# A change to a kernel

A Trainium2 kernel in raw Bass. Each change is traced through the code before it is run; then its result is given, and at the end why.

## The inputs

From the reference program:

~~~python
kernel_name = 'mk_adj_resnorm_d1_adj_r2_a13a8f'
_drawn_inputs = setup_inputs
def setup_inputs(seed: int=0):
    np.random.seed(seed)
    _w = jnp.asarray
    def _rec_inputs():
        import jax
        import jax.numpy as jnp
        _gk = jax.random.key(seed)
        x = -0.0001538 + 1 * jax.random.normal(jax.random.fold_in(_gk, 1), (128, 128, 384), jnp.float32)
        _a = jax.random.bernoulli(jax.random.fold_in(_gk, 2), 0.0625, (128, 128, 128))
        _a = jnp.logical_or(_a, jnp.swapaxes(_a, -1, -2))
        _a = jnp.logical_or(_a, jnp.eye(128, dtype=bool))
        _af = _a.astype(jnp.float32)
        _af = _af * jax.random.uniform(jax.random.fold_in(_gk, 3), (128, 128, 128), jnp.float32, 0.05, 4.42607)
        adj = _af
        return (x, adj)
    x, adj = _rec_inputs()
    def _L0_gnn_setup():
        import jax, jax.numpy as jnp
        import numpy as np
        NUM_HEADS = 12
        HIDDEN = 384
        HEAD = HIDDEN // NUM_HEADS
        SCALE = HIDDEN ** (-0.5)
        key = jax.random.key(seed)
        ks = jax.random.split(key, 8)
        B, N = (16, 256)
        std = HIDDEN ** (-0.5)
        return {'x': jax.random.normal(ks[0], (B, N, HIDDEN), dtype=jnp.float32), 'encoding_bias': jax.random.normal(ks[1], (B, N, N), dtype=jnp.float32), 'Wq': jax.random.normal(ks[2], (HIDDEN, HIDDEN), dtype=jnp.float32) * std, 'Wk': jax.random.normal(ks[3], (HIDDEN, HIDDEN), dtype=jnp.float32) * std, 'Wv': jax.random.normal(ks[4], (HIDDEN, HIDDEN), dtype=jnp.float32) * std, 'bv': jax.random.normal(ks[5], (HIDDEN,), dtype=jnp.float32) * 0.01, 'Wo': jax.random.normal(ks[6], (HIDDEN, HIDDEN), dtype=jnp.float32) * std, 'bo': jax.random.normal(ks[7], (HIDDEN,), dtype=jnp.float32) * 0.01}
    _L0_gnn_all = _L0_gnn_setup()
    _L0_gnn_in = {k: v for k, v in _L0_gnn_all.items() if k in ('Wq', 'Wk', 'Wv', 'bv', 'Wo', 'bo')}
    del _L0_gnn_all
    return {'x': x, 'adj': adj, 'L0_gnn_Wq': _L0_gnn_in['Wq'], 'L0_gnn_Wk': _L0_gnn_in['Wk'], 'L0_gnn_Wv': _L0_gnn_in['Wv'], 'L0_gnn_bv': _L0_gnn_in['bv'], 'L0_gnn_Wo': _L0_gnn_in['Wo'], 'L0_gnn_bo': _L0_gnn_in['bo']}
def setup_inputs(seed=0):
    import zlib
    import numpy as np
    out = dict(_drawn_inputs(seed))
    spreads = {}
    factors = {'L0_gnn_bv': 5.273, 'L0_gnn_bo': 5.82}
    for name, (base, spread) in spreads.items():
        noise = np.random.default_rng([zlib.crc32(name.encode()), seed]).standard_normal(out[name].shape)
        drawn = base * np.exp(spread * noise) if base else spread * noise
        out[name] = jnp.asarray(drawn.astype(out[name].dtype))
    for name, factor in factors.items():
        out[name] = (out[name] * factor).astype(out[name].dtype)
    return out
~~~

## The kernel

This version passes the check below. Parts that the changes do not touch are left out, as marked.

~~~python
import concourse.bass as bass
from concourse import mybir
from contextlib import ExitStack
BATCH, N, HIDDEN, HEADS = 128, 128, 384, 12
HEAD = HIDDEN // HEADS
P = 128
CHUNKS = HIDDEN // P
ROWS = P // HEAD
QUAD = 4
QUADS = BATCH // QUAD
TOK = QUAD * N
QK = 2 * CHUNKS
HALF = HEADS // 2
SCALE = float(HIDDEN) ** -0.5
EPS = 1e-5
# ... lines 16 to 22 stand in the diff
PAIR = 2 * N
PAIR_QUADS = (QUADS - 1,)
LAST = QUADS - 1
TAIL = BATCH - 10
def pair_blocks(n):
# ... lines 28 to 33 stand in the diff
    ACT = mybir.ActivationFunctionType
    ALU = mybir.AluOpType
    AX = mybir.AxisListType
    ctx = ExitStack()
    with ctx:
        def sb(name, shape, dt=f32):
            return ctx.enter_context(nc.sbuf_tensor(name, shape, dt))
        def bank(name):
            return ctx.enter_context(nc.psum_tensor(name, [P, 512], f32))
        def sem(name):
            return ctx.enter_context(nc.semaphore(name))
        x_sb = [sb(f"x_sb{p}", [P, QUAD, HIDDEN]) for p in range(2)]
        adj_sb = [sb(f"adj_sb{p}", [P, QUAD, N]) for p in range(2)]
        xT_raw = sb("xT_raw", [P, CHUNKS, TOK])
        xT_hi = [sb(f"xT_hi{p}", [P, CHUNKS, TOK], f32r) for p in range(2)]
        xT_lo = [sb(f"xT_lo{p}", [P, CHUNKS, TOK], f32r) for p in range(2)]
        qkT = [sb(f"qkT{p}", [P, QK, TOK]) for p in range(2)]
        v_sb = [sb(f"v_sb{p}", [P, QUAD, HIDDEN]) for p in range(2)]
        neg_a = [sb(f"neg_a{p}", [P, HEADS, N]) for p in range(2)]
        neg_max = [sb(f"neg_max{p}", [P, HEADS]) for p in range(2)]
        row_sum = [sb(f"row_sum{p}", [P, HEADS]) for p in range(2)]
        probs = [sb(f"probs{p}", [P, HEADS, N]) for p in range(2)]
        fold = sb("fold", [P, HEADS, N // 2])
        neg_sum = sb("neg_sum", [P, HEADS])
# ... lines 58 to 64 stand in the diff
        stats = sb("stats", [P, 6])
        mean_var = sb("mean_var", [P, 2])
        var_eps = sb("var_eps", [P, 1])
        minus_half = sb("minus_half", [P, 1])
        inv_std = sb("inv_std", [P, 1])
        out_sb = sb("out_sb", [P, QUAD, HIDDEN])
        w_raw = sb("w_raw", [P, CHUNKS, 4 * HIDDEN])
        w_hi = sb("w_hi", [P, CHUNKS, 4 * HIDDEN], f32r)
        w_lo = sb("w_lo", [P, CHUNKS, 4 * HIDDEN], f32r)
# ... lines 74 to 80 stand in the diff
        b_loaded = sem("b_loaded")
        xT_loaded = sem("xT_loaded")
        x_loaded = [sem(f"x_loaded{p}") for p in range(2)]
        adj_loaded = [sem(f"adj_loaded{p}") for p in range(2)]
        out_stored = [sem(f"out_stored{b}") for b in range(QUAD)]
        ident_steps = sem("ident_steps")
        w_hi_done = sem("w_hi_done")
        w_lo_done = sem("w_lo_done")
        xT_hi_done = sem("xT_hi_done")
        xT_lo_done = sem("xT_lo_done")
        qk_psum = sem("qk_psum")
        qk_done = sem("qk_done")
        v_psum = sem("v_psum")
        v_done = sem("v_done")
        scores_psum = sem("scores_psum")
        neg_a_done = sem("neg_a_done")
        exp_done = sem("exp_done")
        fold_done = sem("fold_done")
        mask_steps = sem("mask_steps")
        scale_done = sem("scale_done")
        probs_done = sem("probs_done")
        pT_psum = sem("pT_psum")
        pT_done = sem("pT_done")
        oT_psum = sem("oT_psum")
        oT_hi_done = sem("oT_hi_done")
        oT_lo_done = sem("oT_lo_done")
        y_psum = sem("y_psum")
        y_read = sem("y_read")
        ln_steps = sem("ln_steps")
        inv_std_done = sem("inv_std_done")
        out_done = sem("out_done")
        xb_done = sem("xb_done")
        block = ctx.enter_context(nc.Block())
        @block.sync
        def _(sp):
            for b in range(QUAD):
                sp.sem_inc(out_stored[b], 16)
            def load_x(q):
                sp.dma_start(x_sb[q % 2][:, :, :], x[bass.ds(QUAD * q, QUAD), :, :]
                             .rearrange("b n f -> n b f")).then_inc(x_loaded[q % 2], 16)
            def load_adj(q):
                sp.dma_start(adj_sb[q % 2][:, :, :], adj[bass.ds(QUAD * q, QUAD), :, :]
                             .rearrange("b n m -> n b m")).then_inc(adj_loaded[q % 2], 16)
            def load_xT(q):
                sp.dma_start(xT_raw[:, :, :], xT[bass.ds(q, 1), :, :, :]
                             .rearrange("q p c t -> p (q c) t")).then_inc(xT_loaded, 16)
            load_xT(0)
            for i, w in enumerate((wq_t, wk_t, wv_t, wo_t)):
                sp.dma_start(w_raw[:, :, i * HIDDEN:(i + 1) * HIDDEN],
                             w.rearrange("(c p) o -> p c o", p=P)).then_inc(w_loaded[i], 16)
            for vec, tile in ((bv, bv_sb), (bo, bo_sb)):
                sp.dma_start(tile[:, :], vec.rearrange("(a f) -> a f", a=1).broadcast_to([P, HIDDEN]))\
                  .then_inc(b_loaded, 16)
            load_adj(0)
            load_adj(1)
            sp.wait_ge(xT_lo_done, CHUNKS)
            load_xT(1)
            load_x(0)
            load_x(1)
            sp.wait_ge(xT_lo_done, 2 * CHUNKS)
# ... lines 141 to 147 stand in the diff
                    sp.dma_start(out[bass.ds(QUAD * q + b, 1), :, :].rearrange("b n f -> n (b f)"),
                                 out_sb[:, b, :]).then_inc(out_stored[b], 16)
                    if b == 1 and q + 2 < QUADS:
                        sp.wait_ge(neg_a_done, 16 * q + 16)
                        load_adj(q + 2)
                if q + 2 < QUADS:
                    load_x(q + 2)
            for b in range(QUAD):
                sp.wait_ge(out_stored[b], 16 * (QUADS + 1))
        @block.tensor
        def _(pe):
            def split_product(dst, stat_hi, stat_lo, mov_hi, mov_lo):
                for c in range(CHUNKS):
                    nc.tensor.matmul(dst, stat_hi(c), mov_hi(c), start=(c == 0), stop=False)
                    nc.tensor.matmul(dst, stat_hi(c), mov_lo(c), start=False, stop=False)
                    last = nc.tensor.matmul(dst, stat_lo(c), mov_hi(c), start=False, stop=(c == CHUNKS - 1))
                return last
            def project_qk(q, n, turn):
                p = q % 2
                if q not in PAIR_QUADS:
                    split_product(turn_bank[turn][:, :],
                                  lambda c: w_hi[:, c, n * P:(n + 1) * P], lambda c: w_lo[:, c, n * P:(n + 1) * P],
                                  lambda c: xT_hi[p][:, c, :], lambda c: xT_lo[p][:, c, :]).then_inc(qk_psum, 1)
                    return
                tok = pair_tokens(n)
                for i, k in enumerate(pair_blocks(n)):
                    last = split_product(turn_bank[turn][:, i * PAIR:(i + 1) * PAIR],
                                         lambda c: w_hi[:, c, k * P:(k + 1) * P],
                                         lambda c: w_lo[:, c, k * P:(k + 1) * P],
                                         lambda c: xT_hi[p][:, c, tok], lambda c: xT_lo[p][:, c, tok])
                last.then_inc(qk_psum, 1)
            def project_v(t, turn):
                p, tok = (t // QUAD) % 2, slice((t % QUAD) * N, (t % QUAD + 1) * N)
                split_product(turn_bank[turn][:, 0:HIDDEN],
                              lambda c: xT_hi[p][:, c, tok], lambda c: xT_lo[p][:, c, tok],
                              lambda c: w_hi[:, c, 2 * HIDDEN:3 * HIDDEN],
                              lambda c: w_lo[:, c, 2 * HIDDEN:3 * HIDDEN]).then_inc(v_psum, 1)
            def scores(t):
                p, tok = (t // QUAD) % 2, slice((t % QUAD) * N, (t % QUAD + 1) * N)
                if t > 0:
                    pe.wait_ge(neg_a_done, 4 * t)
# ... lines 189 to 195 stand in the diff
            def transpose_probs(t, pair):
                pe.wait_ge(probs_done, 2 * t + pair + 1)
                for r in range(2):
                    trio = 2 * pair + r
                    if pair == 1:
                        pe.wait_ge(pT_done, 4 * t + r + 1)
                    for c in range(CHUNKS):
                        last = nc.tensor.transpose(pT_bank[r][:, c * N:(c + 1) * N],
                                                   probs[t % 2][:, 3 * trio + c, :], ident[:, :])
                    last.then_inc(pT_psum, 1)
            def attend(t):
                p, b = (t // QUAD) % 2, t % QUAD
                pe.wait_ge(v_done, t + 1)
# ... lines 209 to 295 stand in the diff
                attend(t + 2)
# ... lines 297 to 356 stand in the diff
                project_out(t + 9)
            pe.wait_ge(ident_steps, 2)
            for _ in range(WARM_UP):
                nc.tensor.transpose(turn_bank[0][:, 0:P], ident[:, :], ident[:, :])
            pe.wait_ge(xT_lo_done, CHUNKS)
            for k in range(QK):
                if k <= CHUNKS:
                    pe.wait_ge(w_lo_done, k + 1)
                if k >= 2:
                    pe.wait_ge(qk_done, k - 1)
                project_qk(0, k, k % 2)
            pe.wait_ge(qk_done, QK)
            scores(0)
            pe.wait_ge(w_lo_done, len(W_PARTS))
            project_v(0, 0)
            project_v(1, 1)
            scores(1)
            pe.wait_ge(xT_lo_done, 2 * CHUNKS)
            pe.wait_ge(v_done, 2)
            project_qk(1, 0, 1)
            project_qk(1, 1, 0)
            pe.wait_ge(qk_done, QK + 1)
            project_qk(1, 2, 1)
            transpose_probs(0, 0)
            transpose_probs(0, 1)
            pe.wait_ge(qk_done, QK + 2)
            for q in range(LAST - 2):
                first_half(q)
                second_half(q)
            first_half(LAST - 2)
            last_graphs()
        @block.scalar
        def _(act):
            def keep_xT_hi(q, c):
                act.wait_ge(xT_loaded, 16 * q + 16)
                nc.scalar.activation(xT_hi[q % 2][:, c, :], xT_raw[:, c, :], ACT.Copy).then_inc(xT_hi_done, 1)
            def keep_w_hi(part):
                cols, factor = W_PARTS[part]
                act.wait_ge(w_loaded[cols.start // HIDDEN], 16)
                nc.scalar.activation(w_hi[:, :, cols], w_raw[:, :, cols], ACT.Copy, scale=factor)\
                    .then_inc(w_hi_done, 1)
            def keep_qk(q, n, turn):
                act.wait_ge(qk_psum, QK * q + n + 1)
                if q not in PAIR_QUADS:
                    nc.scalar.activation(qkT[q % 2][:, n, :], turn_bank[turn][:, :], ACT.Copy)\
                        .then_inc(qk_done, 1)
                    return
                blocks = pair_blocks(n)
                nc.scalar.activation(qkT[q % 2][:, blocks[0]:blocks[1] + 1, pair_tokens(n)],
                                     turn_bank[turn][:, :].rearrange("p (k n) -> p k n", k=2), ACT.Copy)\
                    .then_inc(qk_done, 1)
            def exp_trio(t, trio):
                act.wait_ge(neg_a_done, 4 * t + trio + 1)
                for u in range(CHUNKS * trio, CHUNKS * (trio + 1)):
                    last = nc.scalar.activation(probs[t % 2][:, u, :], neg_a[t % 2][:, u, :], ACT.Exp,
                                                bias=neg_max[t % 2][:, u:u + 1], scale=-1.0,
                                                accum_out=row_sum[t % 2][:, u:u + 1])
# ... lines 414 to 439 stand in the diff
                if more2:
# ... lines 441 to 449 stand in the diff
                    keep_qk(LAST, 4, turn)
                if more2:
                    exp_trio(t + 2, 2)
# ... lines 453 to 458 stand in the diff
                    act.wait_ge(v_psum, t + 4)
# ... lines 460 to 468 stand in the diff
                    keep_qk(LAST, 2, turn)
                if t == TAIL + 4:
                    keep_qk(LAST, 3, turn)
                if t == TAIL + 5:
                    keep_qk(LAST, 5, turn)
                if b == 1 and has_after:
                    keep_xT_hi(q + 2, 2)
            for c in range(CHUNKS):
                keep_xT_hi(0, c)
            for part in range(4):
                keep_w_hi(part)
            for k in range(QK):
                keep_qk(0, k, k % 2)
                if k < 2:
                    keep_w_hi(4 + k)
                if k >= CHUNKS:
                    keep_xT_hi(1, k - CHUNKS)
            for trio in range(4):
                exp_trio(0, trio)
            keep_qk(1, 0, 1)
            for trio in range(2):
                exp_trio(1, trio)
            keep_qk(1, 1, 0)
            keep_pT(0, 0)
            keep_pT(0, 1)
            keep_qk(1, 2, 1)
            keep_pT(0, 2)
            keep_pT(0, 3)
            for trio in range(2, 4):
                exp_trio(1, trio)
            for t in range(BATCH):
                graph(t)
        @block.vector
        def _(dve):
            def keep_xT_lo(q, c):
                dve.wait_ge(xT_hi_done, CHUNKS * q + c + 1)
                nc.vector.tensor_tensor(xT_lo[q % 2][:, c, :], xT_raw[:, c, :],
                                        xT_hi[q % 2][:, c, :].bitcast(f32), ALU.subtract).then_inc(xT_lo_done, 1)
            def keep_w_lo(part):
                dve.wait_ge(w_hi_done, part + 1)
                cols, factor = W_PARTS[part]
                nc.vector.scalar_tensor_tensor(out=w_lo[:, :, cols], in0=w_raw[:, :, cols],
                                               scalar=factor,
                                               in1=w_hi[:, :, cols].bitcast(f32), op0=ALU.mult,
                                               op1=ALU.subtract).then_inc(w_lo_done, 1)
            def keep_v(t, turn):
                dve.wait_ge(v_psum, t + 1)
                nc.vector.tensor_tensor(v_sb[(t // QUAD) % 2][:, t % QUAD, :], turn_bank[turn][:, 0:HIDDEN],
                                        bv_sb[:, :], ALU.add).then_inc(v_done, 1)
            def bias_trio(t, trio):
                q, b = t // QUAD, t % QUAD
                if b == 0 and trio == 0:
                    dve.wait_ge(adj_loaded[q % 2], 16 * (q // 2 + 1))
                dve.wait_ge(scores_psum, 4 * t + trio + 1)
# ... lines 523 to 529 stand in the diff
            def mask_sum(t, half):
                u = slice(HALF * half, HALF * (half + 1))
                dve.wait_ge(fold_done, 2 * t + half + 1)
                nc.vector.tensor_reduce(neg_sum[:, u], fold[:, u, :], AX.X, ALU.add).then_inc(mask_steps, 1)
            def mask_reciprocal(t, half):
                u = slice(HALF * half, HALF * (half + 1))
                dve.wait_ge(exp_done, 4 * t + 2 * half + 2)
                nc.vector.reciprocal(inv_sum[:, u], row_sum[t % 2][:, u]).then_inc(mask_steps, 1)
            def mask_live(t, half):
                u = slice(HALF * half, HALF * (half + 1))
                dve.wait_ge(mask_steps, MASK_STEPS * t + 3 * half + 1)
                nc.vector.tensor_tensor(live[:, u], neg_max[t % 2][:, u], neg_sum[:, u],
                                        ALU.logical_or).then_inc(mask_steps, 1)
            def mask_scale(t, half):
                u = slice(HALF * half, HALF * (half + 1))
                dve.wait_ge(mask_steps, MASK_STEPS * t + 3 * half + 3)
                nc.vector.tensor_tensor(row_scale[:, u], live[:, u], inv_sum[:, u], ALU.mult)\
                    .then_inc(scale_done, 1)
            def mask_half(t, half):
                for step in (mask_sum, mask_reciprocal, mask_live, mask_scale):
# ... lines 550 to 563 stand in the diff
                nc.vector.bn_stats(stats[:, :], y_sb[:, :]).then_inc(ln_steps, 1)
            def mean_variance(t):
                dve.wait_ge(ln_steps, LN_STEPS * t + 1)
                nc.vector.bn_aggr(mean_var[:, :], stats[:, :]).then_inc(ln_steps, 1)
            def add_eps(t):
                dve.wait_ge(ln_steps, LN_STEPS * t + 2)
                nc.vector.tensor_scalar(var_eps[:, :], mean_var[:, 1:2], EPS, None, ALU.add)\
                    .then_inc(ln_steps, 1)
            def normalise(t):
                dve.wait_ge(inv_std_done, t + 1)
                dve.wait_ge(out_stored[t % QUAD], 16 * (t // QUAD) + 16)
                nc.vector.tensor_scalar(out_sb[:, t % QUAD, :], y_sb[:, :], mean_var[:, 0:1], inv_std[:, 0:1],
# ... lines 576 to 592 stand in the diff
                    keep_xT_lo(q + 2, 2)
                if b % 2 == 0 and t <= TAIL:
                    keep_v(t + 2, turn)
                if TAIL + 2 <= t <= TAIL + 4:
                    keep_v(t + 2, turn)
                if TAIL + 6 <= t < BATCH - 1:
# ... lines 599 to 615 stand in the diff
            for part in range(len(W_PARTS)):
                keep_w_lo(part)
            for c in range(CHUNKS):
                keep_xT_lo(1, c)
            dve.wait_ge(b_loaded, 32)
            for trio in range(4):
                bias_trio(0, trio)
            keep_v(0, 0)
            keep_v(1, 1)
            mask_half(0, 0)
            for trio in range(4):
                bias_trio(1, trio)
            mask_half(0, 1)
            mask_half(1, 0)
            mask_half(1, 1)
            for t in range(BATCH):
                graph(t)
        @block.gpsimd
        def _(pool):
            def add_bo(t):
                q = t // QUAD
                if t % QUAD == 0:
                    pool.wait_ge(x_loaded[q % 2], 16 * (q // 2 + 1))
                nc.gpsimd.tensor_tensor(x_sb[q % 2][:, t % QUAD, :], x_sb[q % 2][:, t % QUAD, :], bo_sb[:, :],
                                        ALU.add).then_inc(xb_done, 1)
            def fold_half(t, half):
                u = slice(HALF * half, HALF * (half + 1))
                pool.wait_ge(neg_a_done, 4 * t + 2 * half + 2)
                nc.gpsimd.tensor_tensor(fold[:, u, :], neg_a[t % 2][:, u, 0:N // 2],
                                        neg_a[t % 2][:, u, N // 2:N], ALU.add).then_inc(fold_done, 1)
            def scale_half(t, half):
                u = slice(HALF * half, HALF * (half + 1))
                pool.wait_ge(scale_done, 2 * t + half + 1)
                nc.gpsimd.tensor_tensor(probs[t % 2][:, u, :], probs[t % 2][:, u, :],
                                        row_scale[:, u].unsqueeze(2).broadcast_to([P, HALF, N]),
                                        ALU.mult).then_inc(probs_done, 1)
            def inverse_std(t):
                pool.wait_ge(ln_steps, LN_STEPS * t + 3)
# ... lines 654 to 668 stand in the diff
                                    base=0, pattern=[[-1, P]], channel_multiplier=1).then_inc(ident_steps, 1)
            nc.gpsimd.memset(minus_half[:, :], -0.5).then_inc(ident_steps, 1)
            pool.wait_ge(ident_steps, 3)
            pool.wait_ge(b_loaded, 32)
            add_bo(0)
            for t in range(2):
                for half in range(2):
                    fold_half(t, half)
                for half in range(2):
                    scale_half(t, half)
            for t in range(BATCH):
                graph(t)
_OUT = "out_dram"
def kernel(x, adj, L0_gnn_Wq, L0_gnn_Wk, L0_gnn_Wv, L0_gnn_bv, L0_gnn_Wo, L0_gnn_bo):
    import numpy as np
    import concourse.bacc as bacc
    from concourse.bass_utils import run_bass_kernel_spmd
    x_quads = np.asarray(x).reshape(QUADS, QUAD, N, CHUNKS, P)
    arrays = {
        "x_dram": np.ascontiguousarray(x),
        "xT_dram": np.ascontiguousarray(x_quads.transpose(0, 4, 3, 1, 2)).reshape(QUADS, P, CHUNKS, TOK),
        "adj_dram": np.ascontiguousarray(adj),
        "wq_t_dram": np.ascontiguousarray(np.asarray(L0_gnn_Wq).T),
        "wk_t_dram": np.ascontiguousarray(np.asarray(L0_gnn_Wk).T),
        "wv_t_dram": np.ascontiguousarray(np.asarray(L0_gnn_Wv).T),
        "wo_t_dram": np.ascontiguousarray(np.asarray(L0_gnn_Wo).T),
        "bv_dram": np.ascontiguousarray(L0_gnn_bv), "bo_dram": np.ascontiguousarray(L0_gnn_bo),
    }
    nc = bacc.Bacc("TRN2", target_bir_lowering=False, num_devices=1)
    args = [nc.dram_tensor(name, a.shape, mybir.dt.from_np(a.dtype), kind="ExternalInput").ap()
            for name, a in arrays.items()]
    out = nc.dram_tensor(_OUT, (BATCH, N, HIDDEN), mybir.dt.float32, kind="ExternalOutput").ap()
# ... lines 701 to 703 left out
~~~

## The check

Each version is built for the chip and then run in the instruction-level simulator with its race detector on. The run must end, and the outputs must be finite and agree with the reference within bounds. A version can fail by a data race, a semaphore race, a deadlock, NaN or inf, wrong values, a read of memory that it has not written, or a refusal by the build. The simulator fills memory that was never written with NaN and refuses most reads of bytes that still belong to an earlier tile.

## Change 1, to the kernel above

~~~diff
--- before.py
+++ after.py
@@ -16,7 +16,7 @@
 WARM_UP = 30
 BIG = 3.0e38
 LN_STEPS = 3
-ATTEND_BANK = (0, 1, 1, 0)
+TAIL_BANK = (1, 0, 0, 1)
 W_PARTS = ([(slice(k * P, (k + 1) * P), SCALE) for k in range(CHUNKS)] +
            [(slice(i * HIDDEN, (i + 1) * HIDDEN), 1.0) for i in range(1, 4)])
 MASK_STEPS = 6
@@ -28,6 +28,10 @@
     return 2 * (n % CHUNKS), 2 * (n % CHUNKS) + 1
 def pair_tokens(n):
     return slice(PAIR * (n // CHUNKS), PAIR * (n // CHUNKS + 1))
+def home(t):
+    return 0 if t <= TAIL else TAIL_BANK[t % QUAD]
+def in_spare(t):
+    return t <= TAIL and t % 2 == 0
 def attention_kernel(nc, x, xT, adj, wq_t, wk_t, wv_t, wo_t, bv, bo, out):
     f32 = mybir.dt.float32
     f32r = mybir.dt.float32r
@@ -58,7 +62,7 @@
         live = sb("live", [P, HEADS])
         inv_sum = sb("inv_sum", [P, HEADS])
         row_scale = sb("row_scale", [P, HEADS])
-        pT = sb("pT", [P, HEADS, N])
+        pT = [sb(f"pT{p}", [P, HEADS, N]) for p in range(2)]
         oT_hi = sb("oT_hi", [P, CHUNKS, N], f32r)
         oT_lo = sb("oT_lo", [P, CHUNKS, N], f32r)
         y_sb = sb("y_sb", [P, HIDDEN])
@@ -74,7 +78,8 @@
         bv_sb = sb("bv_sb", [P, HIDDEN])
         bo_sb = sb("bo_sb", [P, HIDDEN])
         ident = sb("ident", [P, P])
-        score_bank = [bank(f"score_bank{i}") for i in range(ROWS)]
+        score_bank = ctx.enter_context(nc.psum_tensor("score_bank", [P, ROWS, 512], f32))
+        spare = score_bank[:, 0:CHUNKS, HIDDEN:512]
         pT_bank = [bank(f"pT_bank{i}") for i in range(2)]
         turn_bank = [bank(f"turn_bank{i}") for i in range(2)]
         w_loaded = [sem(f"w_loaded_{name}") for name in "qkvo"]
@@ -141,7 +146,7 @@
             load_xT(2)
             for q in range(QUADS):
                 for b in range(QUAD):
-                    if b == 3 and q + 3 < QUADS:
+                    if b == 2 and q + 3 < QUADS:
                         sp.wait_ge(xT_lo_done, CHUNKS * (q + 3))
                         load_xT(q + 3)
                     sp.wait_ge(out_done, QUAD * q + b + 1)
@@ -189,7 +194,7 @@
                 for c in range(CHUNKS):
                     for r in range(ROWS):
                         row = slice(HEAD * r, HEAD * (r + 1))
-                        last = nc.tensor.matmul(score_bank[r][:, c * N:(c + 1) * N], qkT[p][row, c, tok],
+                        last = nc.tensor.matmul(score_bank[:, r, c * N:(c + 1) * N], qkT[p][row, c, tok],
                                                 qkT[p][row, CHUNKS + c, tok], start=True, stop=True)
                         if c == CHUNKS - 1:
                             last.then_inc(scores_psum, 1)
@@ -209,87 +214,95 @@
                 pe.wait_ge(pT_done, 4 * t + 4)
                 for c in range(CHUNKS):
                     for r in range(ROWS):
-                        h = ROWS * c + r
-                        last = nc.tensor.matmul(turn_bank[ATTEND_BANK[b]][HEAD * r:HEAD * (r + 1), c * N:(c + 1) * N],
-                                                v_sb[p][:, b, HEAD * h:HEAD * (h + 1)],
-                                                pT[:, CHUNKS * r + c, :], start=True, stop=True)
+                        h, part = ROWS * c + r, slice(HEAD * r, HEAD * (r + 1))
+                        if in_spare(t):
+                            dst = score_bank[part, c, HIDDEN:512]
+                        else:
+                            dst = turn_bank[home(t)][part, c * N:(c + 1) * N]
+                        last = nc.tensor.matmul(dst, v_sb[p][:, b, HEAD * h:HEAD * (h + 1)],
+                                                pT[t % 2][:, CHUNKS * r + c, :], start=True, stop=True)
                 last.then_inc(oT_psum, 1)
             def project_out(t):
                 pe.wait_ge(oT_lo_done, t + 1)
-                split_product(turn_bank[ATTEND_BANK[t % QUAD]][:, 0:HIDDEN],
+                split_product(turn_bank[home(t)][:, 0:HIDDEN],
                               lambda c: oT_hi[:, c, :], lambda c: oT_lo[:, c, :],
                               lambda c: w_hi[:, c, 3 * HIDDEN:4 * HIDDEN],
                               lambda c: w_lo[:, c, 3 * HIDDEN:4 * HIDDEN]).then_inc(y_psum, 1)
             def wait_y_read(t):
                 pe.wait_ge(y_read, t + 2)
             def first_half(q):
-                t, kn, ka = QUAD * q, QK * (q + 1), QK * (q + 2)
-                wait_y_read(t - 1)
+                t, kn = QUAD * q, QK * (q + 1)
+                if q > 0:
+                    wait_y_read(t - 2)
+                    attend(t - 1)
                 attend(t)
                 scores(t + 2)
                 transpose_probs(t + 1, 0)
                 pe.wait_ge(qk_done, kn + 3)
                 project_v(t + 2, 1)
-                project_out(t)
+                if q > 0:
+                    project_out(t - 1)
                 transpose_probs(t + 1, 1)
                 pe.wait_ge(v_done, t + 3)
                 project_v(t + 3, 1)
-                wait_y_read(t)
+                wait_y_read(t - 1)
                 project_qk(q + 1, 3, 0)
-                pe.wait_ge(v_done, t + 4)
-                attend(t + 1)
                 scores(t + 3)
                 transpose_probs(t + 2, 0)
+                pe.wait_ge(v_done, t + 4)
+                project_qk(q + 1, 4, 1)
                 pe.wait_ge(qk_done, kn + 4)
-                project_qk(q + 1, 4, 0)
-                project_out(t + 1)
+                project_out(t)
                 transpose_probs(t + 2, 1)
                 pe.wait_ge(qk_done, kn + 5)
-                project_qk(q + 1, 5, 0)
+                project_qk(q + 1, 5, 1)
             def second_half(q):
                 t, kn, ka = QUAD * q, QK * (q + 1), QK * (q + 2)
-                wait_y_read(t + 1)
+                wait_y_read(t)
+                attend(t + 1)
                 attend(t + 2)
-                transpose_probs(t + 3, 0)
                 pe.wait_ge(qk_done, kn + 6)
                 scores(t + 4)
-                project_v(t + 4, 0)
-                project_out(t + 2)
+                transpose_probs(t + 3, 0)
+                project_v(t + 4, 1)
+                project_out(t + 1)
                 transpose_probs(t + 3, 1)
                 pe.wait_ge(v_done, t + 5)
-                project_v(t + 5, 0)
+                project_v(t + 5, 1)
                 pe.wait_ge(xT_lo_done, CHUNKS * (q + 3))
-                wait_y_read(t + 2)
-                project_qk(q + 2, 0, 1)
-                pe.wait_ge(v_done, t + 6)
-                attend(t + 3)
+                wait_y_read(t + 1)
+                project_qk(q + 2, 0, 0)
                 scores(t + 5)
                 transpose_probs(t + 4, 0)
+                pe.wait_ge(v_done, t + 6)
+                project_qk(q + 2, 1, 1)
                 pe.wait_ge(qk_done, ka + 1)
-                project_qk(q + 2, 1, 1)
-                project_out(t + 3)
+                project_out(t + 2)
                 transpose_probs(t + 4, 1)
                 pe.wait_ge(qk_done, ka + 2)
                 project_qk(q + 2, 2, 1)
             def last_graphs():
                 t, k = TAIL, QK * LAST
-                wait_y_read(t - 1)
+                wait_y_read(t - 2)
+                attend(t - 1)
                 attend(t)
                 pe.wait_ge(qk_done, k)
                 scores(t + 2)
                 transpose_probs(t + 1, 0)
-                project_v(t + 2, 0)
-                project_out(t)
+                project_v(t + 2, 1)
+                project_out(t - 1)
                 transpose_probs(t + 1, 1)
                 pe.wait_ge(v_done, t + 3)
-                project_v(t + 3, 0)
+                project_v(t + 3, 1)
+                wait_y_read(t - 1)
+                project_out(t)
                 pe.wait_ge(v_done, t + 4)
                 attend(t + 1)
                 scores(t + 3)
                 transpose_probs(t + 2, 0)
                 pe.wait_ge(xT_lo_done, CHUNKS * QUADS)
                 wait_y_read(t)
-                project_qk(LAST, 0, 1)
+                project_qk(LAST, 0, 0)
                 project_out(t + 1)
                 transpose_probs(t + 2, 1)
                 wait_y_read(t + 1)
@@ -297,60 +310,60 @@
                 scores(t + 4)
                 transpose_probs(t + 3, 0)
                 pe.wait_ge(qk_done, k + 1)
-                project_v(t + 4, 1)
+                project_v(t + 4, 0)
                 project_out(t + 2)
                 transpose_probs(t + 3, 1)
                 pe.wait_ge(v_done, t + 5)
-                project_qk(LAST, 1, 1)
+                project_qk(LAST, 1, 0)
                 pe.wait_ge(qk_done, k + 2)
                 attend(t + 3)
                 scores(t + 5)
                 transpose_probs(t + 4, 0)
                 wait_y_read(t + 2)
-                project_v(t + 5, 0)
+                project_v(t + 5, 1)
                 project_out(t + 3)
                 transpose_probs(t + 4, 1)
                 pe.wait_ge(v_done, t + 6)
-                project_qk(LAST, 2, 0)
+                project_qk(LAST, 2, 1)
                 wait_y_read(t + 3)
                 attend(t + 4)
                 pe.wait_ge(qk_done, k + 3)
                 scores(t + 6)
                 transpose_probs(t + 5, 0)
-                project_v(t + 6, 0)
+                project_v(t + 6, 1)
                 project_out(t + 4)
                 transpose_probs(t + 5, 1)
                 pe.wait_ge(v_done, t + 7)
-                project_qk(LAST, 3, 0)
+                project_qk(LAST, 3, 1)
                 pe.wait_ge(qk_done, k + 4)
                 attend(t + 5)
                 scores(t + 7)
                 transpose_probs(t + 6, 0)
                 wait_y_read(t + 4)
-                project_qk(LAST, 4, 1)
+                project_qk(LAST, 4, 0)
                 project_out(t + 5)
                 transpose_probs(t + 6, 1)
                 pe.wait_ge(qk_done, k + 5)
-                project_qk(LAST, 5, 1)
+                project_qk(LAST, 5, 0)
                 pe.wait_ge(qk_done, k + 6)
                 scores(t + 8)
                 wait_y_read(t + 5)
                 attend(t + 6)
                 transpose_probs(t + 7, 0)
-                project_v(t + 7, 1)
+                project_v(t + 7, 0)
                 project_out(t + 6)
                 transpose_probs(t + 7, 1)
                 scores(t + 9)
                 attend(t + 7)
                 transpose_probs(t + 8, 0)
                 wait_y_read(t + 6)
-                project_v(t + 8, 0)
+                project_v(t + 8, 1)
                 project_out(t + 7)
                 transpose_probs(t + 8, 1)
                 wait_y_read(t + 7)
                 attend(t + 8)
                 transpose_probs(t + 9, 0)
-                project_v(t + 9, 0)
+                project_v(t + 9, 1)
                 project_out(t + 8)
                 transpose_probs(t + 9, 1)
                 attend(t + 9)
@@ -414,26 +427,28 @@
                 last.then_inc(exp_done, 1)
             def keep_pT(t, trio):
                 act.wait_ge(pT_psum, 4 * t + trio + 1)
-                nc.scalar.activation(pT[:, CHUNKS * trio:CHUNKS * (trio + 1), :],
+                nc.scalar.activation(pT[t % 2][:, CHUNKS * trio:CHUNKS * (trio + 1), :],
                                      pT_bank[trio % 2][:, 0:HIDDEN].rearrange("p (c n) -> p c n", c=CHUNKS),
                                      ACT.Copy).then_inc(pT_done, 1)
             def keep_oT_hi(t):
                 act.wait_ge(oT_psum, t + 1)
-                nc.scalar.activation(oT_hi[:, :, :],
-                                     turn_bank[ATTEND_BANK[t % QUAD]][:, 0:HIDDEN]
-                                     .rearrange("p (c n) -> p c n", c=CHUNKS),
-                                     ACT.Copy).then_inc(oT_hi_done, 1)
+                act.wait_ge(y_psum, t)
+                src = spare if in_spare(t) else turn_bank[home(t)][:, 0:HIDDEN].rearrange("p (c n) -> p c n", c=CHUNKS)
+                nc.scalar.activation(oT_hi[:, :, :], src, ACT.Copy).then_inc(oT_hi_done, 1)
             def graph(t):
                 q, b = t // QUAD, t % QUAD
-                turn = 1 - ATTEND_BANK[b]
+                turn = 1 - home(t)
                 has_after = q + 2 < QUADS
                 more, more2 = t + 1 < BATCH, t + 2 < BATCH
                 tail = t >= TAIL
+                if t > TAIL:
+                    keep_oT_hi(t)
+                elif t > 0:
+                    keep_oT_hi(t - 1)
                 if b == 1 and not tail:
-                    keep_qk(q + 1, 3, turn)
+                    keep_qk(q + 1, 3, 0)
                 if b == 3 and not tail:
-                    keep_qk(q + 2, 0, turn)
-                keep_oT_hi(t)
+                    keep_qk(q + 2, 0, 0)
                 if more:
                     keep_pT(t + 1, 0)
                     keep_pT(t + 1, 1)
@@ -441,9 +456,9 @@
                     exp_trio(t + 2, 0)
                     exp_trio(t + 2, 1)
                 if b == 1 and not tail:
-                    keep_qk(q + 1, 4, turn)
+                    keep_qk(q + 1, 4, 1)
                 if b == 3 and not tail:
-                    keep_qk(q + 2, 1, turn)
+                    keep_qk(q + 2, 1, 1)
                 if t == TAIL + 1:
                     keep_qk(LAST, 0, turn)
                 if t == TAIL + 5:
@@ -453,6 +468,8 @@
                 if more:
                     keep_pT(t + 1, 2)
                     keep_pT(t + 1, 3)
+                if t == TAIL:
+                    keep_oT_hi(t)
                 if more2:
                     exp_trio(t + 2, 3)
                 if b == 0 and has_after:
@@ -460,9 +477,9 @@
                     keep_xT_hi(q + 2, 0)
                     keep_xT_hi(q + 2, 1)
                 if b == 1 and not tail:
-                    keep_qk(q + 1, 5, turn)
+                    keep_qk(q + 1, 5, 1)
                 if b == 3 and not tail:
-                    keep_qk(q + 2, 2, turn)
+                    keep_qk(q + 2, 2, 1)
                 if t == TAIL + 2:
                     keep_qk(LAST, 1, turn)
                 if t == TAIL + 3:
@@ -523,7 +540,7 @@
                 for c in range(CHUNKS):
                     u = CHUNKS * trio + c
                     last = nc.vector.tensor_tensor_reduce(
-                        out=neg_a[t % 2][:, u, :], in0=score_bank[trio][:, c * N:(c + 1) * N],
+                        out=neg_a[t % 2][:, u, :], in0=score_bank[:, trio, c * N:(c + 1) * N],
                         in1=adj_sb[q % 2][:, b, :], scale=-1.0, scalar=BIG, op0=ALU.add, op1=ALU.min,
                         accum_out=neg_max[t % 2][:, u:u + 1])
                 last.then_inc(neg_a_done, 1)
@@ -550,14 +567,13 @@
                     step(t, half)
             def keep_oT_lo(t):
                 dve.wait_ge(oT_hi_done, t + 1)
-                nc.vector.tensor_tensor(oT_lo[:, :, :],
-                                        turn_bank[ATTEND_BANK[t % QUAD]][:, 0:HIDDEN]
-                                        .rearrange("p (c n) -> p c n", c=CHUNKS),
-                                        oT_hi[:, :, :].bitcast(f32), ALU.subtract).then_inc(oT_lo_done, 1)
+                src = spare if in_spare(t) else turn_bank[home(t)][:, 0:HIDDEN].rearrange("p (c n) -> p c n", c=CHUNKS)
+                nc.vector.tensor_tensor(oT_lo[:, :, :], src, oT_hi[:, :, :].bitcast(f32), ALU.subtract)\
+                    .then_inc(oT_lo_done, 1)
             def residual(t):
                 dve.wait_ge(xb_done, t + 1)
                 dve.wait_ge(y_psum, t + 1)
-                nc.vector.tensor_tensor(y_sb[:, :], turn_bank[ATTEND_BANK[t % QUAD]][:, 0:HIDDEN],
+                nc.vector.tensor_tensor(y_sb[:, :], turn_bank[home(t)][:, 0:HIDDEN],
                                         x_sb[(t // QUAD) % 2][:, t % QUAD, :], ALU.add).then_inc(y_read, 1)
             def statistics(t):
                 dve.wait_ge(y_read, t + 2)
@@ -576,17 +592,18 @@
                                         ALU.subtract, ALU.mult).then_inc(out_done, 1)
             def graph(t):
                 q, b = t // QUAD, t % QUAD
-                turn = 1 - ATTEND_BANK[b]
+                turn = 1 - home(t)
                 has_after = q + 2 < QUADS
                 more2 = t + 2 < BATCH
                 bias_first = TAIL + 6 <= t < BATCH - 2
-                if not bias_first:
-                    keep_oT_lo(t)
+                g = t if t > TAIL else t - 1
+                if g >= 0 and not bias_first:
+                    keep_oT_lo(g)
                 if more2:
                     for trio in range(4):
                         bias_trio(t + 2, trio)
                 if bias_first:
-                    keep_oT_lo(t)
+                    keep_oT_lo(g)
                 if b == 1 and has_after:
                     keep_xT_lo(q + 2, 0)
                 if b == 2 and has_after:
@@ -599,17 +616,27 @@
                     keep_v(t + 1, turn)
                 if more2:
                     mask_half(t + 2, 0)
-                residual(t)
-                statistics(t)
-                mean_variance(t)
-                add_eps(t)
+                if g >= 0:
+                    residual(g)
+                    statistics(g)
+                    mean_variance(g)
+                    add_eps(g)
                 if b == 1 and has_after:
                     keep_xT_lo(q + 2, 1)
+                if t == TAIL:
+                    keep_oT_lo(t)
                 if b % 2 == 0 and t <= TAIL:
                     keep_v(t + 3, turn)
-                normalise(t)
+                if g >= 0:
+                    normalise(g)
                 if more2:
                     mask_half(t + 2, 1)
+                if t == TAIL:
+                    residual(t)
+                    statistics(t)
+                    mean_variance(t)
+                    add_eps(t)
+                    normalise(t)
             dve.sem_inc(y_read, 1)
             for c in range(CHUNKS):
                 keep_xT_lo(0, c)
@@ -654,15 +681,20 @@
                 nc.gpsimd.tensor_tensor(inv_std[:, :], var_eps[:, :], minus_half[:, :], ALU.pow)\
                     .then_inc(inv_std_done, 1)
             def graph(t):
+                g = t if t > TAIL else t - 1
                 if t + 2 < BATCH:
                     fold_half(t + 2, 0)
                     fold_half(t + 2, 1)
                     scale_half(t + 2, 0)
-                inverse_std(t)
-                if t + 1 < BATCH:
-                    add_bo(t + 1)
+                if g >= 0:
+                    inverse_std(g)
+                    if g + 1 < BATCH:
+                        add_bo(g + 1)
                 if t + 2 < BATCH:
                     scale_half(t + 2, 1)
+                if t == TAIL:
+                    inverse_std(t)
+                    add_bo(t + 1)
             nc.gpsimd.memset(ident[:, :], 0.0).then_inc(ident_steps, 1)
             pool.wait_ge(ident_steps, 1)
             nc.gpsimd.affine_select(out=ident[:, :], in_=ident[:, :], compare_op=ALU.not_equal, fill=1.0,
~~~

### Trace

1. The hunks, in order.
 - `ATTEND_BANK` goes. `TAIL_BANK`, `home(t)` and `in_spare(t)` arrive.
 - `pT` becomes two SBUF tiles.
 - `score_bank` becomes one PSUM tensor `[P, 4, 512]`, and `spare` is columns 384:512 of its first three banks.
 - `load_xT(q+3)` moves from b=3 to b=2.
 - `scores` and `bias_trio` use the new indexing.
 - `attend` sends even t ≤ 118 to the spare columns and odd t to turn bank 0. The PE schedule is shifted by one graph.
 - ACT, DVE and Pool `graph` run their output work for g = t-1 up to TAIL, catch up at t = 118, then use g = t. `keep_oT_hi` gains a `y_psum` wait.

2. Space and operands. PSUM: 4 + 2 + 2 banks = 8, as before. `pT` adds 12·128·4 = 6144 bytes per partition, and the visible tiles come to about 190 KiB against roughly 208 KiB usable. `spare` is `[P, 3, 128]` fp32, partition first, read by ACT and DVE, and DVE has only one PSUM input there. Legal.

3. Does doubling `pT` leave a WAR? `keep_pT(t+1, 0)` overwrites the half read by `attend(t-1)`. In ACT `graph(t)` it follows `keep_oT_hi(t-1)`, which waits `oT_psum >= t`. After TAIL, `keep_oT_hi(t)` stands first. Closed.

4. `oT_hi` reuse: `project_out(t-1)` reads it, and `act.wait_ge(y_psum, t)` holds the overwrite until that product is done. `keep_oT_lo(t)` follows through `oT_hi_done`. Closed.

5. Turn banks, q=1, t=4. `wait_y_read(2)` wants `y_read >= 4`, so bank 0 is free of graph 2's output and `attend(3)` may write it. `project_out(3)` waits `oT_lo_done >= 4`. `project_qk(2, 3, 0)` waits for y of graph 3. `project_out(4)` waits `qk_done >= kn+4`. Bank 1 passes V to V to block 4 to block 5, with `v_done` and `qk_done` waits between. For q=0 the pre-increment of `y_read` meets `wait_y_read(-1)`. These close.

6. Tail banks: home of 119..127 is 1,1,0,0,1,1,0,0,1, so `turn` is 0,0,1,1,0,0,1,1,0. `keep_qk(LAST, 0..5)` then reads 0,0,1,1,0,0, which equals the six `project_qk(LAST, …)` banks. V of 122..127 is produced in 0,1,1,0,1,1 and consumed with those turns. Graph 118 catches up: `project_out(118)` waits `oT_lo_done >= 119`, issued by DVE before `keep_v(121)`, whose `project_v` precedes it on PE. No cycle.

7. Startup deadlock? `graph(0)` skips the g = -1 work on all three engines. In `graph(1)`, `keep_oT_hi(0)` needs `attend(0)` and `y_psum >= 0`. DVE `residual(0)` needs `project_out(0)`, which needs `keep_oT_lo(0)` at the head of the same DVE graph. `add_bo(1)` comes with g=0. SP's earlier `load_xT` waits for `keep_xT_lo(q+2, 2)`, which does not need the stores behind it. It closes.

8. Spare columns and neighbours in the banks. The Trainium skill's PSUM page says that two engines on one bank × quadrant at once collide even at disjoint columns, and that this needs semaphores by bank. So each PE write to banks 0–2 must be ordered against ACT and DVE reads there.
 - `attend(t)` against `bias_trio(t+1)`: for t=4, `wait_y_read(2)` means `residual(2)` finished, and in DVE `graph(3)` it stands behind `bias_trio(5, …)`. DVE is strict FIFO, so this is ordered. At t=0, `pT_done >= 4` descends from `mask_half(0, 1)`, behind `bias_trio(1, …)`. Closed.
 - `scores(t+2)` against `keep_oT_hi(t)`: ACT waits `y_psum >= t`, i.e. `project_out(t-1)`, issued after `scores(t+2)`. Ordered for q > 0; at q = 0, `keep_oT_hi(0)` follows ACT's `keep_pT(1, 3)`, fed by a transpose after `scores(2)`. Closed.

9. The next writer is `scores(t+3)`. Is it ordered after the reads of `spare` for t? For t=4, PE runs `project_out(3)`, `transpose_probs(5, 1)`, `project_v(7, 1)`, `wait_y_read(3)` (`y_read >= 5`), `project_qk(2, 3, 0)`, `scores(7)`, which waits `neg_a_done >= 28`, i.e. `bias_trio(6, 3)`.
 - ACT's `keep_oT_hi(4)` opens `graph(5)`. The last ACT result PE needs before `scores(7)` is `pT_done >= 22`, from `keep_pT(5, 1)` in `graph(4)`. `qk_done >= kn+4`, which would prove `keep_oT_hi(4)` done, is waited only after `scores(7)`.
 - DVE's `keep_oT_lo(4)` opens `graph(5)`, while `bias_trio(6, 3)` and `residual(3)` are both in `graph(4)`. Neither proves it finished.
 So `scores(7)` writes columns 0:384 of banks 0–2, all four quadrants, with nothing ordering it against ACT's and DVE's reads of columns 384:512 there.

10. Would the times overlap? After `transpose_probs(5, 1)`, PE has eighteen projection matmuls, a few microseconds. ACT in that span has two `keep_pT`, three exponentials and two `keep_xT_hi` before `keep_oT_hi(4)`; DVE has the remaining `graph(4)` work before `keep_oT_lo(4)`. Overlap is likely. The second half repeats it: `keep_oT_hi(t+2)` against `scores(t+5)`. No bytes are shared, and the single-matmul `start=True` products make the cleared bits harmless, so values alone would survive.

11. Weighing: slots, values, space and progress close. One fault remains: an unordered PE write and ACT/DVE reads in the same PSUM banks, met first at `scores(3)` against `keep_oT_hi(0)`/`keep_oT_lo(0)`. A pass would need the check to compare bytes only. The forecast is a PSUM bank conflict.

Verdict before the run: it fails with a data race (chance of passing: 36 in 100).

### Result

The version failed with a data race.

~~~text
PsumBankConflict: PSUM bank conflict (core 0): Activation READ(score_bank) and the earlier PE WRITE(score_bank) both use PSUM bank 0, partitions 0-31, and nothing orders them: the earlier instruction is PE instruction #233 and engine Activation is only synchronized with PE instructions through #219.
Prior Instruction I-745 :  PE Matmult out=[dt.float32@score_bank_set+128:[[2048, 128], [1, 128]]] in=[dt.float32@qkT0_set+2432:[[3072, 32], [1, 128]], dt.float32@qkT0_set+896:[[3072, 32], [1, 128]]] start_tensor_calc=True stop_tensor_calc=True tile_size=(32, 128) tile_position=(0, 0) 
Current Instruction I-10823 : ACT Activation wait:S[y_psum]>=0 out=[dt.float32r@oT_hi_set:[[384, 128], [1, 384]]] in=[dt.float32@score_bank_set+384:[[2048, 128], [512, 3], [1, 128]], 0, 1, 0] func=ActivationFunctionType.Copy  update:S[oT_hi_done]++1
~~~

## Trying a fix

Step 9 found this. PE #233, offset 128 of bank 0, is in `scores(3)`; Activation's `keep_oT_hi(0)` knows PE only through #219, the end of `project_v(3, 1)`. PE must wait for the `spare` reads on ACT and DVE; `oT_lo_done` proves both, in either half.

~~~diff
--- before.py
+++ after.py
@@ -248,4 +248,5 @@
                 wait_y_read(t - 1)
                 project_qk(q + 1, 3, 0)
+                pe.wait_ge(oT_lo_done, t + 1)
                 scores(t + 3)
                 transpose_probs(t + 2, 0)
@@ -273,4 +274,5 @@
                 wait_y_read(t + 1)
                 project_qk(q + 2, 0, 0)
+                pe.wait_ge(oT_lo_done, t + 3)
                 scores(t + 5)
                 transpose_probs(t + 4, 0)
~~~

`keep_oT_lo` follows `keep_oT_hi`, so both reads precede `scores`. The waits also put `keep_pT(t+1, 3)` and `keep_pT(t+3, 3)` before the transposes that reuse `pT_bank`, a hole left by moving `attend`. Deadlock is the new risk, but `project_out(t-1)` or `project_out(t+1)` and every V and K product those reads need are issued earlier. In the tail `project_out(118)` already precedes `scores(121)`. Left-out lines or another bank overlap are the remaining doubt. Chance of passing: 86 in 100.

The patched version passed the check.

The run confirms that the two added waits satisfy the check; the patched version was not run on a chip. They cure the fault. What they give up is the freedom to start `scores(t + 3)` and `scores(t + 5)`, and the PE work behind them, before the `spare` reads end. A wait inside `scores` could also give the order, but that form was not run. Neither wait was tested alone, and no message named the `pT_bank` hole that the forecast describes; it rests on reading the code.

## Why change 1 failed

The rule that decides is the one in the check's message, which agrees with the skill page on PSUM: two engines in one bank and quadrant need an order even where their columns are disjoint. Before the change attention went to the turn banks, and ACT did not read the score banks in the printed code, so `scores` had to wait only for DVE's `bias_trio`.

A chip would be harmed if the accesses overlap: the skill page gives a collision error and wrong read data. Not run.

The trace in hindsight. The cause was reached. Step 9 decided it, and step 11 named the very pair. One detail of step 9 is false: `pT_done >= 22` is not the last ACT result that PE needs, because `wait_y_read(3)` follows `residual(3)`, which stands behind `mask_half(6, 0)` on DVE, and that waits for `exp_trio(6, 1)`, later in ACT's `graph(4)`. That is still before `keep_oT_hi(4)`, so the conclusion of step 9 holds. Step 10 says that values alone would survive. On a chip that does not follow, since a colliding read can return wrong data.

Step 8 left ACT's spare read against DVE's `bias_trio(t+2)` reads untested; `exp_trio(t+2, 2)`, earlier on ACT, already waits for those in banks 0–2. No step tested `pT_bank` after `attend(t + 1)` and `attend(t + 3)` moved: their `pT_done` waits used to stand before `transpose_probs(t + 2, 0)` and `transpose_probs(t + 4, 0)`. Without them PE may overwrite `pT_bank` before `keep_pT(t + 1, 2)`, `keep_pT(t + 1, 3)` and their second-half counterparts have read it. Step 11 is therefore false where it says that slots and values close and that one fault remains. The two added waits cover this reuse in both halves.

The result settles that the checker objects to disjoint columns of one bank. The DVE half of step 9, `keep_oT_lo`, is not named by the message but is likely the same fault, and the patched version orders it. The overlap in step 10 is an estimate of timing, not run.

To carry over. When a change puts a second buffer in unused columns of a PSUM bank, check that each later PE write to the same bank and quadrant is ordered after every earlier ACT and DVE read of the new columns, directly or through other waits, and not only after the bank's old reader.
